# A change to a kernel

A Trainium2 kernel in raw Bass. Each change is traced through the code before it is run; then its result is given, and at the end why.

## The inputs

From the reference program:

~~~python
kernel_name = 'mk_xattn_ffn_d4_seqx_r8_9103e9'
~~~

The reference program's inputs, by name, type and shape:

~~~text
x: float32 [64, 64, 256]
ctx_2048: float32 [64, 64, 256]
mask_BxSxS2_ff0: float32 [64, 64, 64]
mask_BxS2_bk0: bool [64, 64]
L0_xattn_wq: float32 [256, 256]
L0_xattn_bq: float32 [256]
L0_xattn_wk: float32 [256, 256]
L0_xattn_bk: float32 [256]
L0_xattn_wv: float32 [256, 256]
L0_xattn_bv: float32 [256]
L0_xattn_wo: float32 [256, 256]
L0_xattn_bo: float32 [256]
L0_ffn_Wq: float32 [256, 512]
L0_ffn_keys: float32 [4, 128, 2, 64]
L0_ffn_e_down: float32 [2048, 256]
L0_ffn_e_up: float32 [2048, 256]
L1_xattn_Wq: float32 [256, 256]
L1_xattn_Wg: float32 [256, 256]
L1_xattn_bg: float32 [256]
L1_xattn_Wkv: float32 [512, 256]
L1_xattn_Wo: float32 [256, 256]
L1_ffn_w_up_q: int32 [1024, 256]
L1_ffn_w_up_scale: float32 [1024, 4]
L1_ffn_b_up: float32 [1024]
L1_ffn_w_up_lora_a: float32 [256, 16]
L1_ffn_w_up_lora_b: float32 [16, 1024]
L1_ffn_w_down_q: int32 [256, 1024]
L1_ffn_w_down_scale: float32 [256, 16]
L1_ffn_b_down: float32 [256]
L1_ffn_w_down_lora_a: float32 [1024, 16]
L1_ffn_w_down_lora_b: float32 [16, 256]
L2_ffn_ln1_w: float32 [256]
L2_ffn_ln2_w: float32 [256]
L2_ffn_wq: float32 [256, 2048]
L2_ffn_wk: float32 [256, 2048]
L2_ffn_wv: float32 [256, 2048]
L2_ffn_wo: float32 [2048, 256]
L2_ffn_gate_w: float32 [16, 256]
L2_ffn_eg_w: float32 [16, 176, 256]
L2_ffn_eu_w: float32 [16, 176, 256]
L2_ffn_ed_w: float32 [16, 256, 176]
L2_ffn_sg_w: float32 [352, 256]
L2_ffn_su_w: float32 [352, 256]
L2_ffn_sd_w: float32 [256, 352]
L3_xattn_norm_w: float32 [256]
L3_xattn_wq: float32 [256, 256]
L3_xattn_wk: float32 [256, 256]
L3_xattn_wv: float32 [256, 256]
L3_xattn_wo: float32 [256, 256]
L3_xattn_wg: float32 [256, 256]
L3_ffn_gate_w: float32 [16, 256]
L3_ffn_wg: float32 [16, 256, 128]
L3_ffn_wu: float32 [16, 256, 128]
L3_ffn_wd: float32 [16, 128, 256]
~~~

## The kernel

This version passes the check below. Parts that the changes do not touch are left out, as marked.

~~~python
import concourse.bass as bass
from concourse import mybir
from contextlib import ExitStack
FP32 = mybir.dt.float32
FP32R = mybir.dt.float32r
BF16 = mybir.dt.bfloat16
U8 = mybir.dt.uint8
U32 = mybir.dt.uint32
I32 = mybir.dt.int32
ALU = mybir.AluOpType
ACT = mybir.ActivationFunctionType
AX = mybir.AxisListType
P = 128
B, S, D = 64, 64, 256
T = B * S
NG = T // P
C = D // P
# ... lines 18 to 23 left out
def some(n):
    return not isinstance(n, int) or n > 0
class Chain:
    def __init__(self, sem, per_tile):
        self.sem, self.per_tile, self.k = sem, per_tile, 0
# ... lines 29 to 35 left out
class Core:
    def __init__(self, nc, ctx, args):
        self.nc, self.args = nc, args
        self.x = ctx.enter_context(nc.sbuf_tensor("x", [P, NG * D], FP32))
        self.ident = ctx.enter_context(nc.sbuf_tensor("ident", [P, P], FP32))
# ... lines 41 to 43 left out
        self.bank = [ctx.enter_context(nc.psum_tensor(f"bank{i}", [P, 512], FP32)) for i in range(8)]
class Stage:
    def __init__(self, core, name):
        self.core, self.nc, self.name = core, core.nc, name
        self.ctx, self.sems = ExitStack(), []
    def sb(self, name, shape, dt=FP32):
        return self.ctx.enter_context(self.nc.sbuf_tensor(f"{self.name}_{name}", shape, dt))
# ... lines 51 to 63 left out
def load_block(core):
# ... lines 65 to 67 left out
    with nc.Block() as block:
# ... lines 69 to 75 left out
        def _(pool):
            nc.gpsimd.memset(core.neghalf[:], -0.5).then_inc(zeroed, 1)
            nc.gpsimd.memset(core.ident[:], 0.0).then_inc(zeroed, 1)
            pool.wait_ge(zeroed, 2)
            nc.gpsimd.affine_select(out=core.ident[:], in_=core.ident[:], compare_op=ALU.not_equal, fill=1.0,
                                    base=0, pattern=[[-1, P]], channel_multiplier=1).then_inc(made, 1)
            pool.wait_ge(made, 1)
            nc.gpsimd.tensor_copy(core.identb[:], core.ident[:]).then_inc(made, 1)
# ... lines 84 to 137 left out
def ffn_stage(core, name, kind, front_kind, blocks, top_k=0, first=0, store=False):
    nc, args, bank, x = core.nc, core.args, core.bank, core.x
    st = Stage(core, name)
    sb, sem = st.sb, st.sem
    NB = blocks
    H = NB * P
    E = 16
# ... lines 145 to 181 left out
    if gated:
        sel, gw = sb("sel", [64, H], FP32R), sb("gw", [P, C, E])
        shifted, pr, pm, cw = sb("shifted", [P, GT, E]), sb("pr", [P, GT, E]), sb("pm", [P, GT, E]), sb("cw", [P, GT, P])
# ... lines 185 to 251 left out
    def transposes_pe(pe, t):
        pe.wait_ge(xn_ready, t + 1)
        for c in range(C):
            F_ = input_bank(pe, t, c)
            for g in range(GT):
                i = nc.tensor.transpose(F_[:, g * P:(g + 1) * P], xn[:, g, c * P:(c + 1) * P], core.ident[:])
# ... lines 258 to 287 left out
    def router_dve(dve, t):
# ... lines 289 to 292 left out
        nc.vector.tensor_reduce(out=rmax[:], in_=logits, axis=AX.X, op=ALU.max).then_inc(router_chain.sem, 1)
        dve.wait_ge(router_chain.sem, router_chain.next())
        nc.vector.tensor_tensor(out=shifted[:], in0=logits, in1=rmax[:].unsqueeze(2).broadcast_to(wide),
                                op=ALU.subtract).then_inc(f_emptied, 1)
        dve.wait_ge(e_ready, t + 1)
        nc.vector.tensor_reduce(out=rsum[:], in_=pr[:], axis=AX.X, op=ALU.add).then_inc(router_chain.sem, 1)
# ... lines 299 to 301 left out
        nc.vector.tensor_tensor(out=pr[:], in0=pr[:], in1=rmax[:].unsqueeze(2).broadcast_to(wide), op=ALU.mult).then_inc(router_chain.sem, 1)
        dve.wait_ge(router_chain.sem, router_chain.next())
        dve.sem_inc(passed, 1)
        for g in range(GT):
            i = nc.vector.max(m8[:, g, :], pr[:, g, :])
        i.then_inc(router_chain.sem, 1)
        dve.wait_ge(router_chain.sem, router_chain.next())
        nc.vector.tensor_tensor(out=pm[:], in0=pr[:], in1=m8[:, :, top_k - 1:top_k].broadcast_to(wide), op=ALU.is_ge).then_inc(router_chain.sem, 1)
        dve.wait_ge(router_chain.sem, router_chain.next())
        nc.vector.tensor_tensor(out=pm[:], in0=pm[:], in1=pr[:], op=ALU.mult).then_inc(router_chain.sem, 1)
        dve.wait_ge(router_chain.sem, router_chain.next())
        nc.vector.tensor_reduce(out=rsum[:], in_=pm[:], axis=AX.X, op=ALU.add).then_inc(router_chain.sem, 1)
# ... lines 314 to 319 left out
        nc.vector.tensor_tensor(out=cw[:, :, 32:32 + E], in0=pm[:], in1=rmax[:].unsqueeze(2).broadcast_to(wide), op=ALU.mult)
        nc.vector.tensor_tensor(out=cw[:, :, 0:E], in0=pm[:], in1=rmax[:].unsqueeze(2).broadcast_to(wide),
                                op=ALU.mult).then_inc(cw_done, 1)
        router_chain.end()
    def router_act(act, t):
        act.wait_ge(f_emptied, t * NF + NTR + 1)
        nc.scalar.activation(pr[:], shifted[:], ACT.Exp).then_inc(e_ready, 1)
    def cwT_pe(pe, t):
        pe.wait_ge(cw_done, t + 1)
        F_ = front_bank(pe, t, NF - 1)
        for g in range(GT):
            i = nc.tensor.transpose(F_[:, g * P:(g + 1) * P], cw[:, g, :], core.ident[:])
# ... lines 332 to 374 left out
    def pick_dve(dve, t, g):
# ... lines 376 to 385 left out
        nc.vector.tensor_tensor(out=cand[:].rearrange("p h (i j) -> p h i j", j=8),
                                in0=s8[:, :, 0, :].unsqueeze(3).broadcast_to([P, NH, 8, 8]),
                                in1=s8[:, :, 1, :].unsqueeze(2).broadcast_to([P, NH, 8, 8]), op=ALU.add).then_inc(peer_chain.sem, 1)
# ... lines 389 to 401 left out
        nc.vector.tensor_tensor(out=wc[:].rearrange("p h (i j) -> p h i j", j=8),
                                in0=wc[:].rearrange("p h (i j) -> p h i j", j=8),
                                in1=past[:].unsqueeze(3).broadcast_to([P, NH, 8, 8]), op=ALU.mult).then_inc(peer_chain.sem, 1)
        dve.wait_ge(peer_chain.sem, peer_chain.next())
        nc.vector.tensor_reduce(out=rest[:], in_=wc[:].rearrange("p h k -> p (h k)"), axis=AX.X, op=ALU.add).then_inc(peer_chain.sem, 1)
        dve.wait_ge(peer_chain.sem, peer_chain.next())
    def sum_pool(pool, t, g, h):
# ... lines 409 to 412 left out
        nc.gpsimd.tensor_tensor(out=sums[:, h % 2, :].rearrange("p (a b) -> p a b", b=P),
                                in0=sims[:, g % 2, h, P:2 * P].unsqueeze(1).broadcast_to([P, NB, P]),
                                in1=sims[:, g % 2, h, 0:NB].unsqueeze(2).broadcast_to([P, NB, P]), op=ALU.add).then_inc(sum_ready, 1)
# ... lines 416 to 431 left out
    def table_pe(pe, t, g):
        pe.wait_ge(w_ready, t * GT + g + 1)
        for n in range(NW):
            F_ = front_bank(pe, t, first_of_table(g) + n)
            for j in range(4):
                blk = 4 * n + j
                i = nc.tensor.transpose(F_[:, j * P:(j + 1) * P], wtab[:, blk * P:(blk + 1) * P], core.ident[:])
# ... lines 439 to 453 left out
    def down_pe(pe, t, j):
# ... lines 455 to 458 left out
        for g in range(GT):
            if split:
                for n, (ph, pw) in enumerate(PARTS):
                    i = nc.tensor.matmul(Y[g // 2][:, (g % 2) * D:(g % 2 + 1) * D], hhs[ph][:, j % 2, g * P:(g + 1) * P],
                                         wds[pw][:, j, :], start=(j == 0 and g % 2 == 0 and n == 0),
                                         stop=(j == NB - 1 and n == len(PARTS) - 1), skip_group_check=True)
            else:
                i = nc.tensor.matmul(Y[g // 2][:, (g % 2) * D:(g % 2 + 1) * D], hh[:, j % 2, g * P:(g + 1) * P], wd[:, j, :],
                                     start=(j == 0 and g % 2 == 0), stop=(j == NB - 1), skip_group_check=True)
# ... lines 468 to 494 left out
    def block_act(act, t, j):
        n = t * NB + j + 1
        act.wait_ge(g_ready, n)
        if relu:
            if some(n - same_buffer(j)):
                act.wait_ge(hh_used, n - same_buffer(j))
            nc.scalar.activation(hhs[0][:, j % 2, :], G[j % 2][:], ACT.Relu, bias=bup[:, j:j + 1]).then_inc(hi_ready, 1)
            if some(n - same_buffer(j)):
                act.wait_ge(lo_ready, n - same_buffer(j))
            nc.scalar.activation(hh[:, j % 2, :], G[j % 2][:], ACT.Relu, bias=bup[:, j:j + 1]).then_inc(hh_ready, 1)
# ... lines 505 to 557 left out
    def residual_dve(dve, t):
# ... lines 559 to 564 left out
        if relu:
# ... lines 566 to 568 left out
            i = nc.vector.tensor_tensor(out=xt, in0=xt, in1=bdn[:].unsqueeze(1).broadcast_to([P, GT, D]), op=ALU.add)
# ... lines 570 to 822 left out
def peer_stage(core):
    nc, args, bank, x = core.nc, core.args, core.bank, core.x
    st = Stage(core, "peer")
    sb, sem = st.sb, st.sem
# ... lines 827 to 829 left out
    E = 2048
# ... lines 831 to 849 left out
    GB, TB, IB, YB = bank[0:2], bank[2:4], bank[4:6], bank[6:8]
# ... lines 851 to 893 left out
    def transposes_pe(pe, t, par):
# ... lines 895 to 897 left out
        for c in range(C):
            for g in range(PG):
                i = nc.tensor.transpose(F[:, c * PU + g * P:c * PU + (g + 1) * P], xn[:, g, c * P:(c + 1) * P], core.ident[:])
# ... lines 901 to 951 left out
    def sums_act(act, t, g, h):
        sims_wait(act, t, g)
        sums_free(act, t, g)
        for b in range(NB):
            i = nc.scalar.activation(tab[g][h][:, b * P:(b + 1) * P], sims[:, g, h, P:2 * P], ACT.Identity,
                                     bias=sims[:, g, h, b:b + 1])
        i.then_inc(sum_act, 1)
    def sums_pool(pool, t, g, h):
        sims_wait(pool, t, g)
        sums_free(pool, t, g)
        nc.gpsimd.tensor_tensor(out=tab[g][h][:].rearrange("p (a b) -> p a b", b=P),
                                in0=sims[:, g, h, P:2 * P].unsqueeze(1).broadcast_to([P, NB, P]),
                                in1=sims[:, g, h, 0:NB].unsqueeze(2).broadcast_to([P, NB, P]), op=ALU.add).then_inc(sum_pool, 1)
    def pick_dve(dve, t, g):
# ... lines 966 to 976 left out
        nc.vector.tensor_tensor(out=cand[:].rearrange("p h (i j) -> p h i j", j=TOP),
                                in0=s8[:, :, 0, :].unsqueeze(3).broadcast_to([P, NH, TOP, TOP]),
                                in1=s8[:, :, 1, :].unsqueeze(2).broadcast_to([P, NH, TOP, TOP]), op=ALU.add).then_inc(pick_chain.sem, 1)
# ... lines 980 to 992 left out
        nc.vector.tensor_tensor(out=wc[:].rearrange("p h (i j) -> p h i j", j=TOP),
                                in0=wc[:].rearrange("p h (i j) -> p h i j", j=TOP),
                                in1=past[:].unsqueeze(3).broadcast_to([P, NH, TOP, TOP]), op=ALU.mult).then_inc(pick_chain.sem, 1)
        dve.wait_ge(pick_chain.sem, pick_chain.next())
        nc.vector.tensor_reduce(out=rest[:, g:g + 1], in_=wc[:].rearrange("p h k -> p (h k)"), axis=AX.X, op=ALU.add).then_inc(picked, 1)
    def mask_dve(dve, t, g, h):
        before = (t * PG + g) * MASKS
# ... lines 1000 to 1011 left out
    def table_pe(pe, t, g, n):
# ... lines 1013 to 1017 left out
        for j in range(4):
            blk = 4 * n + j
            for h in range(NH):
                i = nc.tensor.matmul(TB[n % 2][:, j * P:(j + 1) * P], tab[g][h][:, blk * P:(blk + 1) * P], core.ident[:],
                                     start=(j == 0 and h == 0), stop=(h == NH - 1), is_transpose=True, skip_group_check=True)
# ... lines 1023 to 1058 left out
    def down_pe(pe, t, par, p):
# ... lines 1060 to 1062 left out
        for n in range(2):
            for g in range(PG):
                i = nc.tensor.matmul(YB[par][:, g * D:(g + 1) * D], hh[:, p % 2, n * PU + g * P:n * PU + (g + 1) * P], wd[:, 2 * p + n, :],
                                     start=(p == 0 and n == 0 and g == 0), stop=(p == SLOTS - 1 and n == 1), skip_group_check=True)
# ... lines 1067 to 1184 left out
def self_attention_stage(core):
    nc, args, bank, x = core.nc, core.args, core.bank, core.x
    st = Stage(core, "mha")
    sb, sem = st.sb, st.sem
    NH, HD = 16, 128
# ... lines 1190 to 1204 left out
    pr = sb("pr", [P, 2, GT, P])
# ... lines 1206 to 1219 left out
    s_ready, s_read, e_ready, p_ready = sem("s_ready"), sem("s_read"), sem("e_ready"), sem("p_ready")
    pT_ready, pTs_ready, o_ready, oT_ready, out_done = (sem(n) for n in ("pT_ready", "pTs_ready", "o_ready", "oT_ready", "out_done"))
    shifted = sem("shifted")
    y_used, ms2_ready, r2_ready, tn_ready, stored = (sem(n) for n in ("y_used", "ms2_ready", "r2_ready", "tn_ready", "stored"))
    norm_chain, soft_chain, tail_chain = Chain(sem("norm_chain"), 3), Chain(sem("soft_chain"), NH * 4), Chain(sem("tail_chain"), 6)
# ... lines 1225 to 1263 left out
    def front_pe(pe, t):
# ... lines 1265 to 1267 left out
        for c in range(C):
            if some(t * C + c):
                pe.wait_ge(f_emptied, t * C + c)
            for g in range(GT):
                i = nc.tensor.transpose(V[:, g * P:(g + 1) * P], xr[:, g, c * P:(c + 1) * P], core.ident[:])
# ... lines 1273 to 1357 left out
    def scores_pe(pe, t, s):
# ... lines 1359 to 1361 left out
        if some(n):
            pe.wait_ge(s_read, n)
# ... lines 1364 to 1367 left out
    def softmax_dve(dve, t, s):
        n, wide, p_ = t * NH + s, [P, GT, P], pr[:, s % 2, :, :]
        soft_chain.begin(t, 4 * s)
        dve.wait_ge(s_ready, n + 1)
        if some(n - 1):
            dve.wait_ge(pT_ready, n - 1)
        i = nc.vector.scalar_tensor_tensor(out=p_, in0=Sc[:].rearrange("p (g k) -> p g k", k=P), scalar=SCALE,
                                           in1=causal[:].unsqueeze(1).broadcast_to(wide), op0=ALU.mult, op1=ALU.add)
        i.then_inc(s_read, 1)
        dve.wait_ge(s_read, n + 1)
        nc.vector.tensor_reduce(out=smax[:], in_=p_, axis=AX.X, op=ALU.max).then_inc(soft_chain.sem, 1)
        dve.wait_ge(soft_chain.sem, soft_chain.next())
        nc.vector.tensor_tensor(out=p_, in0=p_, in1=smax[:].unsqueeze(2).broadcast_to(wide),
                                op=ALU.subtract).then_inc(shifted, 1)
    def exp_act(act, t, s):
        n, p_ = t * NH + s, pr[:, s % 2, :, :]
        act.wait_ge(shifted, n + 1)
        nc.scalar.activation(p_, p_, ACT.Exp).then_inc(e_ready, 1)
    def normalize_dve(dve, t, s):
        n, wide, p_ = t * NH + s, [P, GT, P], pr[:, s % 2, :, :]
        dve.wait_ge(e_ready, n + 1)
        nc.vector.tensor_reduce(out=ssum[:], in_=p_, axis=AX.X, op=ALU.add).then_inc(soft_chain.sem, 1)
        dve.wait_ge(soft_chain.sem, soft_chain.next())
        nc.vector.reciprocal(ssum[:], ssum[:]).then_inc(soft_chain.sem, 1)
        dve.wait_ge(soft_chain.sem, soft_chain.next())
        nc.vector.tensor_tensor(out=p_, in0=p_, in1=ssum[:].unsqueeze(2).broadcast_to(wide), op=ALU.mult).then_inc(soft_chain.sem, 1)
        dve.wait_ge(soft_chain.sem, soft_chain.next())
        dve.sem_inc(p_ready, 1)
        if s == NH - 1:
            soft_chain.end()
    def transpose_pe(pe, t, s):
# ... lines 1399 to 1402 left out
        for g in range(GT):
            i = nc.tensor.transpose(PT[:, g * P:(g + 1) * P], pr[:, s % 2, g, :], core.ident[:])
        i.then_inc(pT_ready, 1)
    def transposed_act(act, t, s):
        n = t * NH + s
        act.wait_ge(pT_ready, n + 1)
# ... lines 1409 to 1429 left out
    def out_pe(pe, t, s):
# ... lines 1431 to 1437 left out
        for g in range(GT):
            i = nc.tensor.matmul(Y[g // 2][:, (g % 2) * D:(g % 2 + 1) * D], oT[:, s % 2, g * P:(g + 1) * P], wo[:, s, :],
                                 start=(s == 0 and g % 2 == 0), stop=(s == NH - 1), skip_group_check=True)
# ... lines 1441 to 1481 left out
    def tail_pe(pe, t):
        pe.wait_ge(tn_ready, t + 1)
        pe.wait_ge(v_emptied, (t + 1) * NH + TAIL + 1 if not (isinstance(t, int) and t == NT - 1) else NT * NH)
        for c in range(C):
            if c:
                pe.wait_ge(t_emptied, t * C + c)
            for g in range(GT):
                i = nc.tensor.transpose(V[:, g * P:(g + 1) * P], x1[:, g, c * P:(c + 1) * P], core.ident[:])
# ... lines 1490 to 1604 left out
UNIT = 256
NU = T // UNIT
GU = UNIT // P
# ... lines 1608 to 1617 left out
def quantize_weights_block(core, name, srcs):
    nc, bank = core.nc, core.bank
    st = Stage(core, name)
    sb, sem = st.sb, st.sem
# ... lines 1622 to 1627 left out
    with nc.Block() as block:
# ... lines 1629 to 1636 left out
        def _(dve):
            chain.begin(0)
            dve.wait_ge(w_in, 16 * n_w)
            nc.vector.tensor_reduce(out=sw[:], in_=w[:], axis=AX.X, op=ALU.max, apply_absolute_value=True).then_inc(chain.sem, 1)
# ... lines 1641 to 1651 left out
            for m in range(n_w * C):
                i = nc.vector.tensor_scalar(diag[:, m, :], core.ident[:], sw[:, m:m + 1], None, ALU.mult)
# ... lines 1654 to 1674 left out
def head_attention_stage(core, name, quant):
    nc, args, bank, x = core.nc, core.args, core.bank, core.x
    st = Stage(core, name)
    sb, sem = st.sb, st.sem
    NH, HD, BU = 16, 16, UNIT // S
    H8 = NH // C
# ... lines 1681 to 1683 left out
    hmask = sb("hmask", [P, H8])
    ctxT = [sb(f"ctxT{i}", [P, C, BU, 2, S]) for i in range(2)]
# ... lines 1686 to 1690 left out
    km = [sb(f"km{i}", [P, C, BU, H8, S]) for i in range(2)]
    HV = HD + 1
    vbd = [sb(f"vbd{i}", [P, BU, NH // 2, 2, HV]) for i in range(2)]
    pr = [sb(f"pr{g}", [P, NH, S]) for g in range(GU)]
    pT = sb("pT", [P, NH // 2, P])
    nmax, rsum = sb("nmax", [P, GU, NH]), sb("rsum", [P, NH])
# ... lines 1697 to 1701 left out
    ctx_in = [sem(f"ctx_in{i}") for i in range(2)]
# ... lines 1703 to 1706 left out
    scored, s_read, m_ready, e_ready = (sem(n) for n in ("scored", "s_read", "m_ready", "e_ready"))
    pT_ready, pTs_ready, o_ready = (sem(n) for n in ("pT_ready", "pTs_ready", "o_ready"))
    on_ready, oT_filled, oT_ready, y_ready, y_used = (sem(n) for n in ("on_ready", "oT_filled", "oT_ready", "y_ready", "y_used"))
    soft_chain = Chain(sem("soft_chain"), GU)
    out_chain = Chain(sem("out_chain"), GU * (7 if quant else 2))
    y_chain = Chain(sem("y_chain"), GU)
    if quant:
        swq, swo = sb("swq", [P, D]), sb("swo", [P, D])
        bq, bk, bv, bo = sb("bq", [P, D]), sb("bk", [P, C]), sb("bv", [P, D]), sb("bo", [P, D])
        bkm, bkm_ready = sb("bkm", [P, C, H8]), sem("bkm_ready")
# ... lines 1717 to 1719 left out
        mask = [sb(f"mask{i}", [P, GU, S]) for i in range(2)]
# ... lines 1721 to 1724 left out
    else:
# ... lines 1726 to 1728 left out
        keep = sb("keep", [P, NG, S], U8)
        neg, valid = [sb(f"neg{i}", [P, GU, S]) for i in range(2)], sb("valid", [P, 2, GU])
# ... lines 1731 to 1735 left out
    SB = [bank[0:2], bank[2:4]]
    OB = [bank[4], bank[5]]
    FB = [bank[6], bank[7]]
# ... lines 1739 to 1746 left out
    def norm_dve(dve, t):
# ... lines 1748 to 1759 left out
        if quant:
# ... lines 1761 to 1765 left out
            nc.vector.tensor_reduce(out=sx[:], in_=xn[:], axis=AX.X, op=ALU.max, apply_absolute_value=True).then_inc(norm_chain.sem, 1)
# ... lines 1767 to 1803 left out
    def keys_pe(pe, t, par):
        pe.wait_ge(ctx_in[par], (t // 2 + 1) * n_ctx)
# ... lines 1806 to 1811 left out
    def keys_act(act, t, par):
        fwait_filled(act, t, KEYS)
        if some((t - 1) * GU):
            act.wait_ge(scored, (t - 1) * GU)
        for c in range(C):
            kT = FB[KEYS % 2][:, c * UNIT:(c + 1) * UNIT].rearrange("p (b k) -> p b k", k=S)
            for h in range(H8):
                i = nc.scalar.activation(km[par][:, c, :, h, :], kT, ACT.Identity, scale=hmask[:, h:h + 1],
                                         bias=bkm[:, c, h:h + 1] if quant else 0.0)
        i.then_inc(emptied[KEYS % 2], 1)
    def input_pe(pe, t):
        pe.wait_ge(xn_ready, t + 1)
        F = fbank(pe, t, INPUT)
        src, idt = (qx, core.identb) if quant else (xn, core.ident)
# ... lines 1826 to 1836 left out
                                 ACT.Copy).then_inc(emptied[INPUT % 2], 1)
        else:
            for c in range(C):
                i = nc.scalar.activation(hT_of(par)[:, c, :], FB[INPUT % 2][:, c * UNIT:(c + 1) * UNIT], ACT.Copy, scale=norm_w[:, c:c + 1])
            i.then_inc(emptied[INPUT % 2], 1)
    def queries_pe(pe, t, par):
        pe.wait_ge(emptied[INPUT % 2], t * 3 + INPUT // 2 + 1)
        F = fbank(pe, t, QUERIES)
        if quant:
            for g in range(GU):
                for c in range(C):
                    i = nc.tensor.matmul(F[:, g * D:(g + 1) * D], hT_of(par)[:, c, g * P:(g + 1) * P], wqT[:, c, :],
                                         start=(c == 0), stop=(c == C - 1))
        else:
            for co in range(C):
                for ci in range(C):
                    i = nc.tensor.matmul(F[:, co * UNIT:(co + 1) * UNIT], wqT[:, ci, co * P:(co + 1) * P], hT_of(par)[:, ci, :],
                                         start=(ci == 0), stop=(ci == C - 1))
        i.then_inc(filled[QUERIES % 2], 1)
    def queries_dve(dve, t):
        q_chain.begin(t)
        fwait_filled(dve, t, QUERIES)
        if some((t - 1) * 3 + LAST // 2 + 1):
            dve.wait_ge(filled[LAST % 2], (t - 1) * 3 + LAST // 2 + 1)
        F = FB[QUERIES % 2]
        for g in range(GU):
            i = nc.vector.scalar_tensor_tensor(out=qf[:, g, :], in0=F[:, g * D:(g + 1) * D], scalar=sx[:, g:g + 1], in1=swq[:],
                                               op0=ALU.mult, op1=ALU.mult)
        i.then_inc(q_chain.sem, 1)
        dve.wait_ge(q_chain.sem, q_chain.next())
        dve.sem_inc(emptied[QUERIES % 2], 1)
        nc.vector.tensor_tensor(out=qf[:], in0=qf[:], in1=bq[:].unsqueeze(1).broadcast_to([P, GU, D]), op=ALU.add).then_inc(qf_ready, 1)
    def q_copy(act, t, par, k):
        fwait_filled(act, t, k)
        if some((t - 1) * GU):
            act.wait_ge(scored, (t - 1) * GU)
        nc.scalar.activation(qT[par][:].rearrange("p c t -> p (c t)"), FB[k % 2][:], ACT.Copy,
                             scale=float(HD) ** -0.5).then_inc(emptied[k % 2], 1)
    def values_pe(pe, t, par, n):
        F = fbank(pe, t, (V0, V1)[n])
        for b in range(2):
            for c in range(C):
                tok = ctxT[par][:, c, 2 * n + b, :, :].rearrange("p j k -> p (j k)")
                i = nc.tensor.matmul(F[:, b * D:(b + 1) * D], tok, wvT[:, c, :],
                                     start=(c == 0), stop=(c == C - 1))
        i.then_inc(filled[(V0, V1)[n] % 2], 1)
    def values_act(act, t, par, n):
        k = (V0, V1)[n]
        fwait_filled(act, t, k)
        if some((t - 1) * GU):
            act.wait_ge(o_ready, (t - 1) * GU)
        act.wait_ge(zeroed, 3)
        v = FB[k % 2][:].rearrange("p (b h j d) -> p b h j d", b=2, j=2, d=HD)
        for j in range(2):
            i = nc.scalar.activation(vbd[par][64 * j:64 * j + 64, 2 * n:2 * n + 2, :, j, 0:HD], v[64 * j:64 * j + 64, :, :, j, :], ACT.Copy)
        i.then_inc(emptied[k % 2], 1)
    def transposed_queries_pe(pe, t):
        F = fbank(pe, t, LAST)
        pe.wait_ge(qf_ready, t + 1)
        for c in range(C):
            for g in range(GU):
                i = nc.tensor.transpose(F[:, c * UNIT + g * P:c * UNIT + (g + 1) * P], qf[:, g, c * P:(c + 1) * P], core.ident[:])
        i.then_inc(filled[LAST % 2], 1)
    def gate_pe(pe, t, par, slot, k):
        F = fbank(pe, slot, k)
        for g in range(GU):
            for c in range(C):
                i = nc.tensor.matmul(F[:, g * D:(g + 1) * D], hT[par][:, c, g * P:(g + 1) * P], wgT[:, c, :],
                                     start=(c == 0), stop=(c == C - 1))
        i.then_inc(filled[k % 2], 1)
    def gate_act(act, t, par, slot, k):
        fwait_filled(act, slot, k)
        if some((t - 1) * GU):
            act.wait_ge(y_used, (t - 1) * GU)
        nc.scalar.activation(gate[par][:].rearrange("p g d -> p (g d)"), FB[k % 2][:], ACT.Tanh,
                             scale=0.5).then_inc(emptied[k % 2], 1)
    def scores_pe(pe, t, par, g):
        n = t * GU + g
        QK = LAST if quant else QUERIES
        if g == 0:
# ... lines 1917 to 1933 stand in the diff
        m_chain.begin(t)
        nc.vector.tensor_reduce(out=valid[:, par, :], in_=kp, axis=AX.X, op=ALU.max)
        nc.vector.tensor_scalar(neg[par][:], kp, 1.0, BIG, ALU.subtract, ALU.mult).then_inc(m_chain.sem, 1)
        dve.wait_ge(m_chain.sem, m_chain.next())
    def max_dve(dve, t, par, g):
# ... lines 1939 to 1965 stand in the diff
        pe.wait_ge(e_ready, n + 1)
        for p in range(NH // 2):
            i = nc.tensor.transpose(SB[g][p // 4][:, (p % 4) * P:(p % 4 + 1) * P],
                                    pr[g][:, 2 * p:2 * p + 2, :].rearrange("p h k -> p (h k)"), core.ident[:])
        i.then_inc(pT_ready, 1)
    def transposed_act(act, t, g):
        n = t * GU + g
        act.wait_ge(pT_ready, n + 1)
        if some(n):
            act.wait_ge(o_ready, n)
        for c in range(C):
            i = nc.scalar.activation(pT[:, 4 * c:4 * c + 4, :], SB[g][c][:].rearrange("p (h q) -> p h q", q=P), ACT.Copy)
        i.then_inc(pTs_ready, 1)
    def apply_pe(pe, t, par, g):
        n = t * GU + g
        pe.wait_ge(pTs_ready, n + 1)
        if some(n - 1):
            pe.wait_ge(y_used, n - 1)
        pe.wait_ge(emptied[V1 % 2], t * 3 + V1 // 2 + 1)
        pe.wait_ge(emptied[V0 % 2], t * 3 + V0 // 2 + 1)
        for p in range(NH // 2):
            for b in range(2):
                i = nc.tensor.matmul(OB[g][64 * b:64 * b + 64, p * 2 * HV:(p + 1) * 2 * HV], pT[:, p, 64 * b:64 * b + 64],
                                     vbd[par][:, 2 * g + b, p, :, :].rearrange("p j d -> p (j d)"), start=True, stop=True)
        i.then_inc(o_ready, 1)
    def result_dve(dve, t, par, g):
        n = t * GU + g
        out_chain.begin(t, g * out_chain.per_tile // GU)
        dve.wait_ge(o_ready, n + 1)
        sums = OB[g][:, 0:NH * HV].rearrange("p (h d) -> p h d", d=HV)
        nc.vector.reciprocal(rsum[:], sums[:, :, HD]).then_inc(out_chain.sem, 1)
        dve.wait_ge(out_chain.sem, out_chain.next())
        if not quant:
            nc.vector.tensor_scalar(rsum[:], rsum[:], valid[:, par, g:g + 1], None, ALU.mult).then_inc(out_chain.sem, 1)
            dve.wait_ge(out_chain.sem, out_chain.next())
            if some(n):
                dve.wait_ge(oT_filled, n)
        i = nc.vector.tensor_tensor(out=o[:].rearrange("p (h d) -> p h d", d=HD), in0=sums[:, :, 0:HD],
                                    in1=rsum[:].unsqueeze(2).broadcast_to([P, NH, HD]), op=ALU.mult)
        if not quant:
            i.then_inc(on_ready, 1)
            return
        s_ = so[:, par * GU + g:par * GU + g + 1]
        i.then_inc(out_chain.sem, 1)
        dve.wait_ge(out_chain.sem, out_chain.next())
        nc.vector.tensor_tensor(out=o[:], in0=o[:], in1=bv[:], op=ALU.add).then_inc(out_chain.sem, 1)
        dve.wait_ge(out_chain.sem, out_chain.next())
        nc.vector.tensor_reduce(out=s_, in_=o[:], axis=AX.X, op=ALU.max, apply_absolute_value=True).then_inc(out_chain.sem, 1)
        dve.wait_ge(out_chain.sem, out_chain.next())
        nc.vector.tensor_scalar(s_, s_, 1.0 / 127.0, 1e-8, ALU.mult, ALU.max).then_inc(out_chain.sem, 1)
        dve.wait_ge(out_chain.sem, out_chain.next())
        nc.vector.reciprocal(rso[:], s_).then_inc(out_chain.sem, 1)
        dve.wait_ge(out_chain.sem, out_chain.next())
        nc.vector.scalar_tensor_tensor(out=o[:], in0=o[:], scalar=rso[:], in1=fixed[:, 0:1].broadcast_to([P, D]),
                                       op0=ALU.mult, op1=ALU.add).then_inc(out_chain.sem, 1)
        dve.wait_ge(out_chain.sem, out_chain.next())
        if some(n):
            dve.wait_ge(oT_filled, n)
        nc.vector.scalar_tensor_tensor(out=oq[:], in0=o[:], scalar=MAGIC, in1=fixed[:, 1:2].broadcast_to([P, D]),
                                       op0=ALU.subtract, op1=ALU.add).then_inc(on_ready, 1)
    def result_pe(pe, t, g):
        n = t * GU + g
        pe.wait_ge(on_ready, n + 1)
        src, idt = (oq, core.identb) if quant else (o, core.ident)
        F = OB[g][:].bitcast(BF16) if quant else OB[g]
        for c in range(C):
            i = nc.tensor.transpose(F[:, c * P:(c + 1) * P], src[:, c * P:(c + 1) * P], idt[:])
        i.then_inc(oT_filled, 1)
    def result_act(act, t, g):
        n = t * GU + g
        act.wait_ge(oT_filled, n + 1)
        if some(n):
            act.wait_ge(y_ready, n)
        F = OB[g][:].bitcast(BF16) if quant else OB[g]
        nc.scalar.activation(oT[:].rearrange("p c t -> p (c t)"), F[:, 0:C * P], ACT.Copy).then_inc(oT_ready, 1)
    def out_pe(pe, t, g):
        pe.wait_ge(oT_ready, t * GU + g + 1)
        for c in range(C):
            i = nc.tensor.matmul(OB[g][:, D:2 * D], oT[:, c, :], woT[:, c, :], start=(c == 0), stop=(c == C - 1))
        i.then_inc(y_ready, 1)
    def bias_pool(pool, t):
        pool.wait_ge(xn_ready, t + 1)
        xt = x[:, bass.ds(t * (GU * D), GU * D)].rearrange("p (g d) -> p g d", d=D)
        nc.gpsimd.tensor_tensor(out=xt, in0=xt, in1=bo[:].unsqueeze(1).broadcast_to([P, GU, D]), op=ALU.add).then_inc(xb_ready, 1)
    def residual_dve(dve, t, par, g):
        n = t * GU + g
        dve.wait_ge(y_ready, n + 1)
        Yg = OB[g][:, D:2 * D]
        y_chain.begin(t, g)
        if not quant:
            dve.wait_ge(emptied[LAST % 2], NU * 3 + 1 if isinstance(t, int) and t == NU - 1 else (t + 2) * 3)
        if quant:
            nc.vector.scalar_tensor_tensor(out=y[:, g, :], in0=Yg, scalar=so[:, par * GU + g:par * GU + g + 1], in1=swo[:],
                                           op0=ALU.mult, op1=ALU.mult).then_inc(y_chain.sem, 1)
            dve.wait_ge(y_chain.sem, y_chain.next())
            dve.wait_ge(xb_ready, t + 1)
            nc.vector.tensor_tensor(out=group_x(t, g), in0=group_x(t, g), in1=y[:, g, :], op=ALU.add).then_inc(y_used, 1)
        else:
            nc.vector.scalar_tensor_tensor(out=y[:, g, :], in0=gate[par][:, g, :], scalar=1.0, in1=Yg, op0=ALU.add, op1=ALU.mult).then_inc(y_chain.sem, 1)
            dve.wait_ge(y_chain.sem, y_chain.next())
            nc.vector.scalar_tensor_tensor(out=group_x(t, g), in0=y[:, g, :], scalar=0.5, in1=group_x(t, g),
                                           op0=ALU.mult, op1=ALU.add).then_inc(y_used, 1)
    loads = [(wkT[:], args["wkT" if quant else "z_wkT"].rearrange("(c p) o -> p c o", p=P)),
             (wvT[:], args["wvT" if quant else "z_wvT"].rearrange("(c p) o -> p c o", p=P)),
             (hmask[:], args["hmask"])]
    if quant:
        loads += [(bq[:], args["bq"]), (bk[:], args["bk"]), (bv[:], args["bv"]), (bo[:], args["bo"])]
    else:
        loads += [(wqT[:], args["z_wqT"].rearrange("(c p) o -> p c o", p=P)), (woT[:], args["z_woT"].rearrange("(c p) o -> p c o", p=P)),
                  (wgT[:], args["z_wgT"].rearrange("(c p) o -> p c o", p=P)), (norm_w[:], args["norm_w"]),
                  (keep[:], args["keep"].rearrange("p (g k) -> p g k", k=S))]
    n_in, n_ctx = 16 * len(loads), 16 * (2 * C + (1 if quant else 0))
    def load_ctx(sp, t, par):
        if some((t - 2) * 3 + V1 // 2 + 1):
            sp.wait_ge(filled[V1 % 2], (t - 2) * 3 + V1 // 2 + 1)
        sp.sem_inc(passed, 1)
        if some((t - 2) * 3 + V0 // 2 + 1):
            sp.wait_ge(filled[V0 % 2], (t - 2) * 3 + V0 // 2 + 1)
        sp.sem_inc(passed, 1)
        if quant:
            if some((t - 1) * GU):
                sp.wait_ge(scored, (t - 1) * GU)
            sp.sem_inc(passed, 1)
        src = args["ctxT"].rearrange("(c p) n -> p c n", p=P)[:, :, bass.ds(t * UNIT, UNIT)]
        for c in range(C):
            for j in range(2):
                sp.dma_start(ctxT[par][:, c, :, j, :], src[:, c, :].rearrange("p (b k) -> p b k", k=S)).then_inc(ctx_in[par], 16)
        if quant:
            sp.dma_start(mask[par][:], args["mask"].rearrange("(g p) k -> p g k", p=P)[:, bass.ds(t * GU, GU), :]).then_inc(ctx_in[par], 16)
    def exists(t):
        return not isinstance(t, int) or 0 <= t < NU
    def back(t, par, g, k):
        return (t - (k - g + 1) // 2, (par + (k - g + 1) // 2) % 2, (g + k) % 2)
    def unit_pe(pe, t, par):
        nxt = 1 - par
        for g in range(GU):
            (t1, p1, g1), (t2, p2, g2), (t3, p3, g3) = (back(t, par, g, k) for k in (1, 2, 3))
            if exists(t):
                scores_pe(pe, t, par, g)
            if exists(t3):
                out_pe(pe, t3, g3)
            if exists(t1):
                transpose_pe(pe, t1, g1)
            if g == 0 and exists(t + 1):
                input_pe(pe, t + 1)
                keys_pe(pe, t + 1, nxt)
                queries_pe(pe, t + 1, nxt)
            if g == 1 and quant and exists(t + 1):
                transposed_queries_pe(pe, t + 1)
            if exists(t1):
                apply_pe(pe, t1, p1, g1)
            if exists(t2):
                result_pe(pe, t2, g2)
            if g == 1 and exists(t + 1):
                values_pe(pe, t + 1, nxt, 0)
                values_pe(pe, t + 1, nxt, 1)
            if g == 1 and not quant and exists(t + 1):
                if exists(t):
                    gate_pe(pe, t, par, t + 1, LAST)
                else:
                    pe.wait_ge(emptied[LAST % 2], 2)
                    pe.sem_inc(filled[LAST % 2], 1)
            if g == 0 and not quant and exists(t - 1) and not exists(t):
                gate_pe(pe, t - 1, nxt, t, KEYS)
    def unit_act(act, t, par):
        nxt = 1 - par
        for g in range(GU):
            (t1, p1, g1), (t2, p2, g2), (t3, p3, g3) = (back(t, par, g, k) for k in (1, 2, 3))
            if exists(t1):
                transposed_act(act, t1, g1)
            if g == 0 and exists(t + 1):
                input_act(act, t + 1, nxt)
            if g == 1 and quant and exists(t + 1):
                q_copy(act, t + 1, nxt, LAST)
            if exists(t):
                exp_act(act, t, g)
            if exists(t2):
                result_act(act, t2, g2)
            if g == 0 and exists(t + 1):
                if not quant:
                    q_copy(act, t + 1, nxt, QUERIES)
                keys_act(act, t + 1, nxt)
            if g == 1 and exists(t + 1):
                values_act(act, t + 1, nxt, 0)
                values_act(act, t + 1, nxt, 1)
            if g == 1 and not quant and exists(t + 1):
                if exists(t):
                    gate_act(act, t, par, t + 1, LAST)
                else:
                    act.wait_ge(filled[LAST % 2], 3)
                    act.sem_inc(emptied[LAST % 2], 1)
            if g == 0 and not quant and exists(t - 1) and not exists(t):
                gate_act(act, t - 1, nxt, t, KEYS)
    def unit_dve(dve, t, par):
        nxt = 1 - par
        for g in range(GU):
            (t1, p1, g1), (t2, p2, g2), (t3, p3, g3) = (back(t, par, g, k) for k in (1, 2, 3))
            if exists(t):
                max_dve(dve, t, par, g)
            if exists(t3):
                residual_dve(dve, t3, p3, g3)
            if g == 0 and quant and exists(t + 1):
                queries_dve(dve, t + 1)
            if exists(t1):
                result_dve(dve, t1, p1, g1)
# ... lines 2171 to 2187 left out
    with nc.Block() as block:
# ... lines 2189 to 2210 left out
        def _(dve):
            dve.wait_ge(weights_in, n_in)
            dve.wait_ge(core.x_in, 64)
            if quant:
                nc.vector.tensor_tensor(out=bkm[:], in0=bk[:].unsqueeze(2).broadcast_to([P, C, H8]),
                                        in1=hmask[:].unsqueeze(1).broadcast_to([P, C, H8]), op=ALU.mult).then_inc(bkm_ready, 1)
# ... lines 2217 to 2232 left out
def linear_attention_stage(core):
    nc, args, bank, x = core.nc, core.args, core.bank, core.x
    st = Stage(core, "lin")
    sb, sem = st.sb, st.sem
    HD, H8, BU = 16, 8, UNIT // S
    W = P + H8
    wqT, wgT, woT = sb("wqT", [P, C, D]), sb("wgT", [P, C, D]), sb("woT", [P, C, D])
    wkvT = sb("wkvT", [P, C, 2 * D])
    bg, hmask, bdmask = sb("bg", [P, D]), sb("hmask", [P, H8]), sb("bdmask", [P, P])
# ... lines 2242 to 2253 left out
    rz = sb("rz", [P, C, H8])
    o, oT = sb("o", [P, GU, D]), sb("oT", [P, GU, C * P])
    weights_in, passed = sem("weights_in"), st.passed()
    ctx_in = [sem(f"ctx_in{i}") for i in range(2)]
# ... lines 2258 to 2262 left out
        sem(n) for n in ("kv_filled", "kv_ready", "o_ready", "on_ready", "oT_filled", "oT_ready", "y_ready", "y_used"))
# ... lines 2264 to 2269 left out
    FB = [bank[6], bank[7]]
# ... lines 2271 to 2306 left out
    def keys_pe(pe, t, par):
        pe.wait_ge(ctx_in[par], (t // 2 + 1) * 16)
# ... lines 2309 to 2328 left out
    def input_pe(pe, t):
        pe.wait_ge(xn_ready, t + 1)
        F = fbank(pe, t, INPUT)
        for c in range(C):
            for g in range(GU):
                i = nc.tensor.transpose(F[:, c * UNIT + g * P:c * UNIT + (g + 1) * P], xn[:, g, c * P:(c + 1) * P], core.ident[:])
# ... lines 2335 to 2365 left out
    def map_act(act, t, m):
        act.wait_ge(low_ready, 2 * t + m + 1)
        nc.scalar.activation(low[:], low[:], ACT.Exp).then_inc(low_exp, 1)
    def gate_dve(dve, t):
# ... lines 2370 to 2372 left out
        nc.vector.tensor_tensor(out=graw[:], in0=FB[GATE % 2][:].rearrange("p (g d) -> p g d", d=D),
                                in1=bg[:].unsqueeze(1).broadcast_to([P, GU, D]), op=ALU.add).then_inc(emptied[GATE % 2], 1)
# ... lines 2375 to 2390 left out
    def summary_dve(dve, t):
        if some(t * GU):
            dve.wait_ge(o_ready, t * GU)
        for b in range(BU):
            dve.wait_ge(kv_filled, t * BU + b + 1)
            prod = KV[b][:, 0:C * (P + 1)].rearrange("p (c w) -> p c w", w=P + 1)
            nc.vector.tensor_tensor(out=kv[:, b, :, 0:P], in0=prod[:, :, 0:P], in1=bdmask[:].unsqueeze(1).broadcast_to([P, C, P]), op=ALU.mult)
            nc.vector.tensor_tensor(out=kv[:, b, :, P:W], in0=prod[:, :, P:P + 1].broadcast_to([P, C, H8]),
                                    in1=hmask[:].unsqueeze(1).broadcast_to([P, C, H8]), op=ALU.mult).then_inc(kv_ready, 1)
    def apply_pe(pe, t, par, g):
# ... lines 2401 to 2404 left out
        for b in (2 * g, 2 * g + 1):
            for c in range(C):
                i = nc.tensor.matmul(OB[g][64 * (b % 2):64 * (b % 2) + 64, c * W:(c + 1) * W],
                                     qT[par][:, c * UNIT + b * S:c * UNIT + (b + 1) * S], kv[:, b, c, :], start=True, stop=True)
        i.then_inc(o_ready, 1)
    def result_dve(dve, t, par, g):
# ... lines 2411 to 2419 left out
        nc.vector.tensor_tensor(out=o4, in0=res[:, :, 0:P].rearrange("p c (h d) -> p c h d", d=HD),
                                in1=rz[:].unsqueeze(3).broadcast_to([P, C, H8, HD]), op=ALU.mult).then_inc(out_chain.sem, 1)
# ... lines 2422 to 2425 left out
    def result_pe(pe, t, g):
        pe.wait_ge(on_ready, t * GU + g + 1)
        for c in range(C):
            i = nc.tensor.transpose(OB[g][:, c * P:(c + 1) * P], o[:, g, c * P:(c + 1) * P], core.ident[:])
# ... lines 2430 to 2445 left out
    def load_ctx(sp, t, par):
# ... lines 2447 to 2449 left out
        sp.dma_start(ctxT[par][:], args["ctxT"].rearrange("(c p) n -> p c n", p=P)[:, :, bass.ds(t * UNIT, UNIT)]).then_inc(ctx_in[par], 16)
# ... lines 2451 to 2550 left out
def memory_attention_stage(core):
    nc, args, bank, x = core.nc, core.args, core.bank, core.x
    st = Stage(core, "mem")
    sb, sem = st.sb, st.sem
    ctxT = [sb(f"ctxT{i}", [P, C, UNIT]) for i in range(2)]
    ctx = [sb(f"ctx{i}", [P, GU, D]) for i in range(2)]
    keep = sb("keep", [P, NG, S], U8)
    neg, valid = sb("neg", [P, GU, S]), sb("valid", [P, GU])
# ... lines 2559 to 2562 left out
    pr = sb("pr", [P, GU, S])
# ... lines 2564 to 2567 left out
    ctx_in = [sem(f"ctx_in{i}") for i in range(2)]
    var_ready, rstd_ready, xn_ready, zeroed = sem("var_ready"), sem("rstd_ready"), sem("xn_ready"), sem("zeroed")
    hT_filled, hT_ready, scored, s_read, shifted, e_ready = (sem(n) for n in ("hT_filled", "hT_ready", "scored", "s_read", "shifted", "e_ready"))
    p_ready, pT_filled, pT_ready, y_ready, y_used = (sem(n) for n in ("p_ready", "pT_filled", "pT_ready", "y_ready", "y_used"))
    norm_chain, soft_chain = Chain(sem("norm_chain"), 2), Chain(sem("soft_chain"), 5)
    FB, SB, TB, YB = bank[0], bank[1], bank[2], bank[3]
# ... lines 2574 to 2597 left out
    def input_pe(pe, t):
# ... lines 2599 to 2601 left out
        for c in range(C):
            for g in range(GU):
                i = nc.tensor.transpose(FB[:, c * UNIT + g * P:c * UNIT + (g + 1) * P], xn[:, g, c * P:(c + 1) * P], core.ident[:])
        i.then_inc(hT_filled, 1)
    def input_act(act, t):
        act.wait_ge(hT_filled, t + 1)
        if some(t):
            act.wait_ge(scored, t)
        nc.scalar.activation(hT[:].rearrange("p c t -> p (c t)"), FB[:], ACT.Copy).then_inc(hT_ready, 1)
    def scores_pe(pe, t, par):
        pe.wait_ge(hT_ready, t + 1)
        pe.wait_ge(ctx_in[par], (t // 2 + 1) * 32)
        if some(t):
            pe.wait_ge(s_read, t)
        for b in range(2 * GU):
            for c in range(C):
                i = nc.tensor.matmul(SB[64 * (b % 2):64 * (b % 2) + 64, (b // 2) * S:(b // 2 + 1) * S], hT[:, c, b * S:(b + 1) * S],
                                     ctxT[par][:, c, b * S:(b + 1) * S], start=(c == 0), stop=(c == C - 1))
        i.then_inc(scored, 1)
    def softmax_dve(dve, t):
        soft_chain.begin(t)
        kp, wide = keep[:, bass.ds(t * GU, GU), :], [P, GU, S]
        nc.vector.tensor_reduce(out=valid[:], in_=kp, axis=AX.X, op=ALU.max)
        nc.vector.tensor_scalar(neg[:], kp, 1.0, BIG, ALU.subtract, ALU.mult).then_inc(soft_chain.sem, 1)
        dve.wait_ge(soft_chain.sem, soft_chain.next())
        dve.wait_ge(scored, t + 1)
        nc.vector.scalar_tensor_tensor(out=pr[:], in0=SB[:, 0:GU * S].rearrange("p (g k) -> p g k", k=S), scalar=float(D) ** -0.5,
                                       in1=neg[:], op0=ALU.mult, op1=ALU.add).then_inc(s_read, 1)
        dve.wait_ge(s_read, t + 1)
        nc.vector.tensor_reduce(out=smax[:], in_=pr[:], axis=AX.X, op=ALU.max).then_inc(soft_chain.sem, 1)
        dve.wait_ge(soft_chain.sem, soft_chain.next())
        nc.vector.tensor_tensor(out=pr[:], in0=pr[:], in1=smax[:].unsqueeze(2).broadcast_to(wide), op=ALU.subtract).then_inc(shifted, 1)
    def exp_act(act, t):
        act.wait_ge(shifted, t + 1)
        nc.scalar.activation(pr[:], pr[:], ACT.Exp).then_inc(e_ready, 1)
    def normalize_dve(dve, t):
        soft_chain.begin(t, 2)
        dve.wait_ge(e_ready, t + 1)
        nc.vector.tensor_reduce(out=rsum[:], in_=pr[:], axis=AX.X, op=ALU.add).then_inc(soft_chain.sem, 1)
        dve.wait_ge(soft_chain.sem, soft_chain.next())
        nc.vector.reciprocal(rsum[:], rsum[:]).then_inc(soft_chain.sem, 1)
        dve.wait_ge(soft_chain.sem, soft_chain.next())
        nc.vector.tensor_tensor(out=rsum[:], in0=rsum[:], in1=valid[:], op=ALU.mult).then_inc(soft_chain.sem, 1)
        dve.wait_ge(soft_chain.sem, soft_chain.next())
# ... lines 2646 to 2648 left out
        for b in range(2):
            half = slice(64 * b, 64 * b + 64)
            i = nc.vector.tensor_tensor(out=pbd[half, :, 64 * b:64 * b + 64], in0=pr[half, :, :],
                                        in1=rsum[half, :].unsqueeze(2).broadcast_to([64, GU, S]), op=ALU.mult)
        i.then_inc(p_ready, 1)
    def transpose_pe(pe, t):
        pe.wait_ge(p_ready, t + 1)
        if some(t):
            pe.wait_ge(pT_ready, t)
        for g in range(GU):
            i = nc.tensor.transpose(TB[:, g * P:(g + 1) * P], pbd[:, g, :], core.ident[:])
        i.then_inc(pT_filled, 1)
    def transposed_act(act, t):
# ... lines 2662 to 2664 left out
        nc.scalar.activation(pT[:], TB[:, 0:UNIT], ACT.Copy).then_inc(pT_ready, 1)
    def readout_pe(pe, t, par):
        pe.wait_ge(pT_ready, t + 1)
# ... lines 2668 to 2676 left out
    def load_ctx(sp, t, par):
# ... lines 2678 to 2680 left out
        sp.dma_start(ctxT[par][:], args["ctxT"].rearrange("(c p) n -> p c n", p=P)[:, :, bass.ds(t * UNIT, UNIT)]).then_inc(ctx_in[par], 16)
        sp.dma_start(ctx[par][:], args["ctx"].rearrange("(g p) d -> p g d", p=P)[:, bass.ds(t * GU, GU), :]).then_inc(ctx_in[par], 16)
# ... lines 2683 to 2702 left out
    with nc.Block() as block:
        @block.sync
        def _(sp):
            sp.dma_start(keep[:], args["keep"].rearrange("p (g k) -> p g k", k=S)).then_inc(weights_in, 16)
# ... lines 2707 to 2733 left out
        core = Core(nc, ctx, args)
# ... lines 2735 to 2753 left out
def lay_out(i):
# ... lines 2755 to 2764 left out
    a["mask"] = i["mask_BxSxS2_ff0"].reshape(T, S)
    a["keep"] = c(np.repeat(i["mask_BxS2_bk0"], S, axis=0).reshape(NG, P, S).transpose(1, 0, 2).reshape(P, NG * S))
# ... lines 2767 to 2780 left out
    a["up_s"] = c(np.repeat(i["L1_ffn_w_up_scale"].T, 64, axis=0))
    a["down_q"] = c(i["L1_ffn_w_down_q"].T)
    a["down_s"] = c(np.repeat(i["L1_ffn_w_down_scale"].T, 64, axis=0))
# ... lines 2784 to 2799 left out
    a["causal"] = np.where((q[:, None] // S == q[None, :] // S) & (q[:, None] >= q[None, :]), 0.0, -1e9).astype(np.float32)
# ... lines 2801 to 2825 left out
def kernel(**inputs):
# ... lines 2827 to 2831 left out
    return r.results[0]["out_0_dram"].reshape(B, S, D)
~~~

## The check

Each version is built for the chip and then run in the instruction-level simulator with its race detector on. The run must end, and the outputs must be finite and agree with the reference within bounds. A version can fail by a data race, a semaphore race, a deadlock, NaN or inf, wrong values, a read of memory that it has not written, or a refusal by the build. The simulator fills memory that was never written with NaN and refuses most reads of bytes that still belong to an earlier tile.

## Change 1, to the kernel above

~~~diff
--- before.py
+++ after.py
@@ -1917,17 +1917,12 @@
             pe.wait_ge(emptied[QK % 2], t * 3 + QK // 2 + 1)
         if some(n - 1):
             pe.wait_ge(pTs_ready, n - 1)
-        if quant:
-            for c in range(C):
-                nc.tensor.matmul(SB[g][c][:].rearrange("p (h k) -> p h k", k=S), core.ident[:],
-                                 mask[par][:, g, :].unsqueeze(1).broadcast_to([P, H8, S]), start=True, stop=False, skip_group_check=True)
         if g == 0:
             pe.wait_ge(emptied[KEYS % 2], t * 3 + KEYS // 2 + 1)
         for c in range(C):
             for b in range(2):
                 i = nc.tensor.matmul(SB[g][c][64 * b:64 * b + 64, :], qT[par][:, c, (2 * g + b) * S:(2 * g + b + 1) * S],
-                                     km[par][:, c, 2 * g + b, :, :].rearrange("p h k -> p (h k)"), start=not quant, stop=(not quant or b == 1),
-                                     skip_group_check=True)
+                                     km[par][:, c, 2 * g + b, :, :].rearrange("p h k -> p (h k)"), start=True, stop=True)
         i.then_inc(scored, 1)
     def neg_dve(dve, t, par):
         kp = keep[:, bass.ds(t * GU, GU), :]
@@ -1939,27 +1934,23 @@
         n = t * GU + g
         soft_chain.begin(t, g)
         dve.wait_ge(scored, n + 1)
-        if quant:
-            for c in range(C):
-                i = nc.vector.tensor_reduce(out=nmax[:, g, c * H8:(c + 1) * H8], in_=SB[g][c][:].rearrange("p (h k) -> p h k", k=S),
-                                            axis=AX.X, op=ALU.max)
-            i.then_inc(soft_chain.sem, 1)
-        else:
-            if some(n - 1):
-                dve.wait_ge(pT_ready, n - 1)
-            for c in range(C):
-                i = nc.vector.tensor_tensor(out=pr[g][:, c * H8:(c + 1) * H8, :], in0=SB[g][c][:].rearrange("p (h k) -> p h k", k=S),
-                                            in1=neg[par][:, g, :].unsqueeze(1).broadcast_to([P, H8, S]), op=ALU.add)
-            i.then_inc(s_read, 1)
-            dve.wait_ge(s_read, n + 1)
-            nc.vector.tensor_reduce(out=nmax[:, g, :], in_=pr[g][:], axis=AX.X, op=ALU.max).then_inc(soft_chain.sem, 1)
+        if quant and g == 0:
+            dve.wait_ge(ctx_in[par], (t // 2 + 1) * n_ctx)
+        if some(n - 1):
+            dve.wait_ge(pT_ready, n - 1)
+        add = mask[par] if quant else neg[par]
+        for c in range(C):
+            i = nc.vector.tensor_tensor(out=pr[g][:, c * H8:(c + 1) * H8, :], in0=SB[g][c][:].rearrange("p (h k) -> p h k", k=S),
+                                        in1=add[:, g, :].unsqueeze(1).broadcast_to([P, H8, S]), op=ALU.add)
+        i.then_inc(s_read, 1)
+        dve.wait_ge(s_read, n + 1)
+        nc.vector.tensor_reduce(out=nmax[:, g, :], in_=pr[g][:], axis=AX.X, op=ALU.max).then_inc(soft_chain.sem, 1)
         dve.wait_ge(soft_chain.sem, soft_chain.next())
         nc.vector.tensor_scalar(nmax[:, g, :], nmax[:, g, :], -1.0, None, ALU.mult).then_inc(m_ready, 1)
     def exp_act(act, t, g):
         act.wait_ge(m_ready, t * GU + g + 1)
         for h in range(NH):
-            s_ = SB[g][h // H8][:, (h % H8) * S:(h % H8 + 1) * S] if quant else pr[g][:, h, :]
-            i = nc.scalar.activation(pr[g][:, h, :], s_, ACT.Exp, bias=nmax[:, g, h:h + 1])
+            i = nc.scalar.activation(pr[g][:, h, :], pr[g][:, h, :], ACT.Exp, bias=nmax[:, g, h:h + 1])
         i.then_inc(e_ready, 1)
     def transpose_pe(pe, t, g):
         n = t * GU + g
~~~

### Trace

1. The hunks, in order.
 - `scores_pe`: the quant-only loop is removed (identity stationary, `mask[par]` moving, `start=True, stop=False` into `SB[g][c]`). The score matmuls now carry `start=True, stop=True`. Buffers: `SB`, `mask`, `qT`, `km`; semaphore `scored`.
 - `max_dve`: the quant branch that reduced `SB[g][c]` directly is removed. Both kinds now add `mask[par]` or `neg[par]` into `pr[g]`. New waits for quant: `ctx_in[par]` at g == 0, `pT_ready` and `s_read`.
 - `exp_act`: quant now reads `pr[g]` rather than `SB[g]`, in place.

2. Score matmuls: can the two `start=True` matmuls of b = 0 and b = 1 clear each other's bits? The output is `SB[g][c][64 * b:64 * b + 64, :]`. So b = 0 covers partitions 0–63 (quadrants 0 and 1) and b = 1 covers 64–127 (quadrants 2 and 3). By the Trainium skill's PSUM page, the start clears the bank on the written quadrants only. With a single matmul per region there is nothing to accumulate, and 512 fp32 columns fill exactly one bank. This is numerically sound: the mask that PE formerly placed in PSUM is added later by DVE.

3. Removed wait: did the deleted loop carry any? It had none of its own. `scores_pe` keeps `pTs_ready >= n - 1`, the g == 0 wait on `emptied[QK % 2]`, and `emptied[KEYS % 2]`. The loop did, however, make PE the engine that read `mask[par]`, so `scored` used to mark the end of that read. Step 8 takes this up.

4. Operands of the new add. `in0` is PSUM `SB[g][c]` viewed as [128, 8, 64], `in1` is SBUF `mask[par][:, g, :]` broadcast to [128, 8, 64], and the output is `pr[g][:, c * H8:(c + 1) * H8, :]`, [128, 8, 64]. Only one tensor input lies in PSUM, which VectorE allows. `mask` is declared `[P, GU, S]` in the quant branch and `pr` is outside the branch, so both names exist. `neg` exists only for non-quant, and `mask[par] if quant else neg[par]` evaluates only the chosen side.

5. `pr[g]` reuse. Group n writes `pr[g]`, last used by group n − 2. `dve.wait_ge(pT_ready, n - 1)` covers it: at n = 2 the wait is for 1, group 0's transposes; at n = 31 it is for 30, group 29's. `some(n - 1)` skips n = 0 and n = 1, where no earlier user exists. `exp_act` follows `m_ready`, which follows the reduction of `pr[g]`, and the PE transposes follow `e_ready`. The two adds write disjoint halves of `pr[g]`, and `s_read >= n + 1` after the second precedes the reduction on an in-order engine.

6. `SB[g]` reuse. DVE now reads it before `m_ready`; `transpose_pe` writes the same banks after `e_ready`, so that order holds. Group n + 2's scores wait for `pTs_ready >= n + 1`, which ACT gives after it has read the transposes of group n. No bank conflict appears between DVE and PE on the same group. `soft_chain` still gets one increment per group, matching `Chain(sem("soft_chain"), GU)`.

7. Deadlock? In `unit_pe` order PE issues scores of group n, then transposes of group n − 1. DVE at group n needs `pT_ready >= n - 1`, meaning group n − 2, which PE transposed in the previous slot. ACT's `exp_act` of n − 2 needs only `m_ready`. No cycle arises in the printed lines. The `ctx_in[par]` wait uses `n_ctx = 16 * (2 * C + 1)` = 80 for quant: t = 0 waits for 80, t = 2 for 160. The fifth DMA is the mask, so this wait truly covers the first arrival.

8. Mask overwrite. Does anything hold the DMA of a later unit into `mask[par]` until DVE has finished? `load_ctx` for unit t waits for `filled[V1 % 2]`, `filled[V0 % 2]` (values of unit t − 2) and then, for quant, `sp.wait_ge(scored, (t - 1) * GU)`. It then issues the DMA into `mask[par][:]`.
 With t = 2, par = 0: the scored wait is for 2, which PE's matmuls for groups 0 and 1 of unit 0 supply. Group 1's increment comes from `i.then_inc(scored, 1)` in `scores_pe(0, 1)`.
 DVE's `max_dve(0, par 0, g = 1)` begins with `dve.wait_ge(scored, n + 1)`, also 2. So the same increment releases both the SP's DMA into `mask[0]` and the DVE add that reads `mask[0][:, 1, :]`. Neither waits for the other.

9. Is there an indirect order? For SP to be after the DVE read of group 1, PE would have to wait on something after that read before incrementing `scored` to 2. It cannot, since that read itself waits for the increment. The `filled` waits concern the values of unit 0, which `values_pe` writes in the slot before unit 0's scores, so they are earlier still. `sp.sem_inc(passed, 1)` is an increment, not a wait. SP waits for neither `s_read`, `m_ready` nor `e_ready` in `load_ctx`.

10. Middle and last trips. For t = 8 the wait is `scored >= 14`, given by group 13 (unit 6, g = 1); DVE's read for group 13 waits for the same 14. For t = 15 it is 28, group 27, unit 13 on par 1. Each load from t = 2 on has the same gap. Before the change, PE's read of `mask` preceded its own increment of `scored`, so that wait was sufficient.

11. Could the new `ctx_in` wait help? It runs on DVE and orders the read after the arrival of the mask, not before the next DMA. Could it be a semaphore race, because unit t + 2's DMAs may raise `ctx_in[par]` while DVE stands at the wait? Those DMAs follow `scored`, which follows `keys_pe`'s wait for the same full 80 per unit. So the value DVE needs was already complete through the earlier five DMAs, and later increments only pass it.

12. Call sites of `load_ctx` lie in left-out lines (2171 to 2210). An extra wait there could hide the gap, but the guard for the mask is printed inside `load_ctx`, and the change does not touch it.

13. Weighing: arithmetic, shapes, banks, `pr` reuse and counts hold. The one fault is the write-after-read on `mask[par]` between SP's DMA and the DVE add, open on every load from t = 2. The race detector should report it whether or not the bytes actually arrive early; wrong values would only be a consequence. The forecast is a data race.

Verdict before the run: it fails with a data race (chance of passing: 5 in 100).

### Result

The version failed with a data race.

~~~text
RaceCondition: Single-core race (core 0)
WRITE(att8_mask0) without proper synchronization with prior op READ(att8_mask0) which is DVE instruction #48, but this WRITE is only synchronized with DVE instructions through #46. The current op is SDMA packets on HWDGE queue of SP (qSPDynamicHW) engines 0,1,2,3,4,5,6,7,8,9,10,11,12,13,14,15 (#27 on engine 0).
Prior Instruction I-1673 : DVE TensorTensor out=[dt.float32@att8_pr0_set+512:[[1024, 128], [1, 512]]] in=[dt.float32@bank1_set:[[512, 128], [1, 512]], dt.float32@att8_mask0_set:[[128, 128], [0, 8], [1, 64]]] op=AluOpType.add  update:S[att8_s_read]++1
Current Instruction I-221 :  SP DMACopy out=[dt.float32@att8_mask0_set:[[128, 128], [64, 2], [1, 64]]] in=[dt.float32@in_mask_dram_set+32768:[[64, 128], [8192, 2], [1, 64]]] queue=qSPDynamicHW mode=Copy oob_is_err=True cce_op=AluOpType.bypass single_packet=False ant_dge_precooked=True  update:S[att8_ctx_in0]+=16
~~~

## Trying a fix

Step 8 found this fault. The write at `in_mask_dram_set+32768` is unit 2's load of `att8_mask0`; DVE #48, reading `bank1` into `att8_pr0`, is group 0's second add, behind the same gap as group 1's. `scored` covers neither; `s_read` covers both.

~~~diff
--- before.py
+++ after.py
@@ -2076,5 +2076,5 @@
         if quant:
             if some((t - 1) * GU):
-                sp.wait_ge(scored, (t - 1) * GU)
+                sp.wait_ge(s_read, (t - 1) * GU)
             sp.sem_inc(passed, 1)
         src = args["ctxT"].rearrange("(c p) n -> p c n", p=P)[:, :, bass.ds(t * UNIT, UNIT)]
~~~

`s_read` reaches 2 on group 1's second add, so unit 2's load follows every read of `mask[0]`; the count `(t - 1) * GU` fits later units too. DVE needs no data from load t to finish unit t - 2, so no cycle shows. Increments of `s_read` are in DVE order, and the number of `passed` increments is unchanged. The remaining risk is left-out code that pairs `passed` with the old wait, or a second fault hidden so far. A pass is likely. Chance of passing: 88 in 100.

The patched version passed the check.

The pass confirms that `s_read` in `load_ctx` closes the gap; the patched version was not run on a chip. It cures the fault, for group 0 and group 1 alike, and keeps the whole change. It gives up the overlap of a mask's load, and of the `ctxT` loads that `load_ctx` issues behind the same wait and ahead of the mask's load, with the DVE adds of unit t - 2. The forecast's doubt about left-out uses of `passed` did not come true.

## Why change 1 failed

The rule, from the code: a buffer's refill must be ordered after its last reader has completed, and a wait on what enables that reader does not do that. Before the change PE read the mask ahead of its own increment, and matmuls complete in program order (Trainium skill, TensorE page), so `scored` marked the read's end.

A chip is exposed too: the Trainium skill's overview calls unsynchronised access to one memory a real hazard. Whether the mask would arrive early there is not run.

The trace in hindsight. The forecast was right. Step 8 decided it: `scored` releases both the DMA and the DVE add. It argues with group 1, and the message names group 0's second add.

Recounted: `n_ctx` 80, `ctx_in` waits 80 and 160, `scored` waits 2, 14 and 28, and group 29 for n = 31 all hold.

Step 12 rested on left-out call sites; the message settles that no wait there orders the pair. Step 11's doubt about `ctx_in` rests on its own argument; the patched version does not test it, since its `s_read` guard already puts unit t + 2's DMAs after DVE's wait.

To carry over. When a change moves a buffer's read from one engine to another, check every wait that guards the buffer's refill: together they must order the refill after the new reader has completed, by that reader's own count or by an event that follows it. The event that lets that reader start is not enough.
